# A change to a kernel

A Trainium2 kernel in Tile. Each change is traced through the code before it is run; then its result is given, and at the end why.

## The inputs

The reference program's inputs, by name, type and shape:

~~~text
x: float32 [4, 256, 256]
ctx_512: float32 [4, 64, 64]
g_xattn: float32 [4]
g_ffn: float32 [4]
L0_xattn_Wq: float32 [2048, 256]
L0_xattn_w_kc_q: float32 [16, 128, 192]
L0_xattn_w_kc_kv: float32 [16, 128, 64]
L0_xattn_W_qr: float32 [16, 192, 64]
L0_xattn_W_kr: float32 [16, 64, 64]
L0_xattn_Wo: float32 [256, 2048]
L0_ffn_gate_w: float32 [16, 256]
L0_ffn_gate_b: float32 [16]
L0_ffn_w1: float32 [16, 176, 256]
L0_ffn_b1: float32 [16, 176]
L0_ffn_w2: float32 [16, 256, 176]
L0_ffn_b2: float32 [16, 256]
L0_ffn_w3: float32 [16, 176, 256]
L0_ffn_b3: float32 [16, 176]
L0_ffn_ws1: float32 [352, 256]
L0_ffn_bs1: float32 [352]
L0_ffn_ws2: float32 [256, 352]
L0_ffn_bs2: float32 [256]
L0_ffn_ws3: float32 [352, 256]
L0_ffn_bs3: float32 [352]
L1_xattn_Wq: float32 [2048, 256]
L1_xattn_w_kc_q: float32 [16, 128, 192]
L1_xattn_w_kc_kv: float32 [16, 128, 64]
L1_xattn_W_qr: float32 [16, 192, 64]
L1_xattn_W_kr: float32 [16, 64, 64]
L1_xattn_Wo: float32 [256, 2048]
L1_ffn_w1: float32 [1024, 256]
L1_ffn_b1: float32 [1024]
L1_ffn_w2: float32 [256, 1024]
L1_ffn_b2: float32 [256]
L2_xattn_Wq: float32 [256, 256]
L2_xattn_Wkv_expand: float32 [512, 64]
L2_xattn_Wout: float32 [256, 256]
L2_ffn_weight: float32 [256, 256]
L2_ffn_bias: float32 [256]
L3_xattn_Wq: float32 [256, 256]
L3_xattn_Wkv_expand: float32 [512, 64]
L3_xattn_Wout: float32 [256, 256]
L3_ffn_gate_w: float32 [256, 8]
L3_ffn_w_gate_up: float32 [8, 256, 1024]
L3_ffn_w_down: float32 [8, 512, 256]
L3_ffn_shared_gate_up: float32 [256, 1024]
L3_ffn_shared_down: float32 [512, 256]
~~~

## The kernel

This version passes the check below. Parts that the changes do not touch are left out, as marked.

~~~python
from contextlib import ExitStack
import numpy as np
import concourse.bass as bass
import concourse.tile as tile
from concourse import mybir
from concourse.masks import make_identity
from concourse._compat import with_exitstack
F32 = mybir.dt.float32
BF16 = mybir.dt.bfloat16
F16 = mybir.dt.float16
I32 = mybir.dt.int32
U32 = mybir.dt.uint32
AF = mybir.ActivationFunctionType
ALU = mybir.AluOpType
AX = mybir.AxisListType
P = 128
B, S, D = 4, 256, 256
T = B * S
NT = T // P
TH = 512
NG = T // TH
TPG = TH // P
L, DC = 64, 64
NH, DK, CQ, CQH, R = 16, 128, 192, 96, 64
NP = NH // 2
EPS = 1e-5
NEG = -1e30
LOWEST = -3e38
TAKEN = 3e38
ROUND = 12582912.0
# ... lines 31 to 33 left out
PEK = 4
E3, F3 = 8, 512
K3 = 2
def _blocks(experts, keep):
    return (T * keep + experts * (P - 1)) // P
# ... lines 39 to 41 left out
BIG = E3 * W3
X0W = E0 * W0
HALF = 16384
NOWHERE = 16384.0
C_SLOTS = 3
@with_exitstack
def tile_flamingo(ctx: ExitStack, tc: tile.TileContext, a: dict, out: bass.AP):
    nc = tc.nc
    const = ctx.enter_context(tc.tile_pool(name="const", bufs=1))
    sb = ctx.enter_context(tc.tile_pool(name="sb", bufs=2))
    dram = ctx.enter_context(tc.tile_pool(name="dram", bufs=1, space=bass.MemoryType.DRAM))
    psum = ctx.enter_context(tc.tile_pool(name="psum", bufs=2, space=bass.MemoryType.PSUM))
    def ps_mm():
        return psum.tile([P, 512], F32, tag="mm", name="mm", bufs=4)
    def ps_wide():
        return psum.tile([P, 2, 512], F32, tag="wide", name="wide", bufs=2)
    def t4(shape, name, dtype=F32):
        return sb.tile(shape, dtype, tag="t4", name=name, bufs=6)
    def region(tag, cols, name):
        return sb.tile([P, cols], F32, tag=tag, name=name, bufs=1)
    class Carver:
        def __init__(self, *regions):
            self.left = list(regions)
        def __call__(self, shape, dtype=F32):
            n = int(np.prod(shape[1:]))
            words = n if dtype in (F32, I32) else (n + 1) // 2
            i = next(i for i, r in enumerate(self.left) if r.shape[1] >= words)
            cut = self.left[i][: shape[0], :words]
            self.left[i] = self.left[i][:, words:]
            if dtype != F32:
                cut = cut.bitcast(dtype)[:, :n]
            if len(shape) == 3:
                return cut.rearrange("p (a b) -> p a b", a=shape[1])
            if len(shape) == 4:
                return cut.rearrange("p (a b c) -> p a b c", a=shape[1], b=shape[2])
            return cut
    def small(shape, name, bufs=3):
        return sb.tile(shape, F32, tag=name, name=name, bufs=bufs)
    copies = [0]
    def evacuate(dst, src):
        copies[0] += 1
        if copies[0] % 2:
            nc.scalar.copy(dst, src)
        else:
            nc.vector.tensor_copy(dst, src)
    x = [const.tile([P, D], F32, tag=f"x{t}", name=f"x{t}") for t in range(NT)]
    big = const.tile([P, BIG], F32, tag="big", name="big")
    for t in range(NT):
        nc.sync.dma_start(out=x[t], in_=a["x"][t * P : (t + 1) * P, :])
    def constant(name, shape, src):
        c = const.tile(shape, F32, tag=name, name=name)
        nc.gpsimd.dma_start(out=c, in_=src)
        return c
    ctx2 = t4([P, B, DC], "ctx2")
    for j in range(2):
        nc.gpsimd.dma_start(out=ctx2[j * L : (j + 1) * L], in_=a["ctx"].rearrange("b l d -> l b d"))
    ropek = constant("ropek", [P, 2, DC], a["ropek"])
    gates = constant("gates", [P, 8], a["g"].partition_broadcast(P))
    ropeq = constant("ropeq", [CQH, 2, 2, S], a["ropeq"])
    gate0 = constant("gate0", [P, 2, E0], a["L0_gate"])
    gate0_b = constant("gate0_b", [P, E0], a["L0_gate_b"].partition_broadcast(P))
    b1_1 = constant("b1_1", [P, 8], a["L1_b1"])
    gate3 = constant("gate3", [P, 2, E3], a["L3_gate"])
    def output_bias(name, src):
        c = const.tile([P, D], F32, tag="b2", name=name)
        nc.gpsimd.dma_start(out=c[: src.shape[0]], in_=src)
        return c
    b2_0 = output_bias("b2_0", a["L0_b2"])[:X0]
    ident = const.tile([P, P], F32, tag="ident", name="ident")
    make_identity(nc, ident)
    ones = const.tile([P, P], F32, tag="ones", name="ones")
    nc.gpsimd.memset(ones, 1.0)
    eps = const.tile([P, 1], F32, tag="eps", name="eps")
    nc.gpsimd.memset(eps, EPS)
    causal = const.tile([P, L], F32, tag="causal", name="causal")
    nc.gpsimd.memset(causal, 0.0)
    nc.gpsimd.affine_select(
        out=causal, in_=causal, compare_op=ALU.is_ge, fill=NEG, base=0, pattern=[[-1, L]], channel_multiplier=1
    )
    heads = const.tile([P, 8], F32, tag="heads", name="heads")
    nc.gpsimd.memset(heads, 1.0)
    nc.gpsimd.affine_select(
        out=heads, in_=heads, compare_op=ALU.is_ge, fill=0.0, base=0, pattern=[[-16, 8]], channel_multiplier=1
    )
    nc.gpsimd.affine_select(
        out=heads, in_=heads, compare_op=ALU.is_ge, fill=0.0, base=15, pattern=[[16, 8]], channel_multiplier=-1
    )
    def counted(name, shape, pattern, dtype, base=0, channel=0):
        n = int(np.prod(shape[1:]))
        i = t4([P, n], "count", I32)
        nc.gpsimd.iota(i[: shape[0]], pattern=pattern, base=base, channel_multiplier=channel)
        c = const.tile([shape[0], n], dtype, tag=name, name=name)
        nc.vector.tensor_copy(c, i[: shape[0]])
        return c
    place = counted("place", [P, P], [[1, P]], F16)
    row1 = counted("row1", [P, 1], [[0, 1]], F32, base=1, channel=1)
    block = counted("block", [P, NB0], [[1, NB0]], F32)
    full = counted("full", [P, 8], [[P, 8]], F32)
    tile_of = counted("tile_of", [P, K0 * NT], [[1, K0 * NT]], F16)
    expert_of = counted("expert_of", [96, 1], [[0, 1]], F32, channel=1)
    for lo in (32, 64):
        nc.vector.tensor_scalar(expert_of[lo : lo + 32], expert_of[lo : lo + 32], float(lo), None, ALU.subtract)
    before = const.tile([P, P], F16, tag="before", name="before")
    nc.vector.tensor_scalar(before, place, row1, None, ALU.is_ge)
    ones16 = const.tile([P, P], F16, tag="ones16", name="ones16")
    nc.vector.memset(ones16, 1.0)
    upto = const.tile([P, E0, E0], F16, tag="upto", name="upto")
    nc.gpsimd.memset(upto, 1.0)
    nc.gpsimd.affine_select(
        out=upto, in_=upto, compare_op=ALU.is_ge, fill=0.0, base=0, pattern=[[1, E0], [-1, E0]], channel_multiplier=0
    )
    bias_t = t4([96, 2 * F0], "bias_t")
    nc.vector.memset(bias_t, 0.0)
    for lo in (0, 32, 64):
        nc.gpsimd.dma_start(out=bias_t[lo : lo + X0], in_=a["L0_b13"])
    bias_0 = const.tile([96, 2 * F0], BF16, tag="bias_0", name="bias_0")
    nc.vector.tensor_copy(bias_0, bias_t)
    for rows in (slice(32, 64), slice(64, 96), slice(64, 96)):
        nc.vector.tensor_tensor(bias_t[rows], bias_t[rows], bias_0[rows], ALU.subtract)
        nc.vector.tensor_copy(bias_0[rows], bias_t[rows])
    shared_is = const.tile([96, 2], BF16, tag="shared_is", name="shared_is")
    for j in range(2):
        nc.vector.tensor_scalar(shared_is[:, j : j + 1], expert_of, float(E0 + j), None, ALU.is_equal)
    def whole(src, parts=P):
        def load(w):
            nc.sync.dma_start(out=w[:parts, : src.shape[1]], in_=src)
        return load
    def halves(src, n):
        def load(w):
            nc.sync.dma_start(
                out=w[:, : n * src.shape[1]].rearrange("p (c f) -> p c f", c=n),
                in_=src.rearrange("(c p) f -> p c f", p=P),
            )
        return load
    def head_attention(layer, quant):
        def load(w):
            nc.sync.dma_start(out=w[:, :1024], in_=a[f"L{layer}_q_out"])
            nc.sync.dma_start(out=w[:DC, 1024:1536], in_=a[f"L{layer}_kv"])
            if quant:
                nc.sync.dma_start(
                    out=w[:, 1536:2048].rearrange("p (c d) -> p c d", c=2),
                    in_=a["L2_weight"].rearrange("(c p) d -> p c d", p=P),
                )
        return load
# ... lines 186 to 191 left out
    loads += [(f"L1_w{i}", whole(a[f"L1_w{i}"])) for i in (1, 2)]
    loads += [("L2", head_attention(2, True)), ("L3", head_attention(3, False))]
    loads += [("L3_sgu", halves(a["L3_shared_gate_up"], 2)), ("L3_sd", halves(a["L3_shared_down"], 4))]
    loaded: dict = {}
    at = [0, 0]
    def issue():
        while at[0] < len(loads) and at[0] - at[1] < C_SLOTS:
            name, load = loads[at[0]]
            w = sb.tile([P, 2048], F32, tag="C", name=f"w_{name}", bufs=C_SLOTS)
            load(w)
            loaded[name] = w
            at[0] += 1
    def used(name):
        del loaded[name]
        at[1] += 1
        issue()
    def load_experts0(lo, hi):
        w = big[:, lo * W0 : hi * W0].rearrange("p (e n) -> p e n", n=W0)
        for name, parts, at, n in (("w13", P, 0, W0U), ("w2", FC0, W0U, 2 * D)):
            nc.sync.dma_start(
                out=w[:parts, :, at : at + n],
                in_=a[f"L0_{name}"][:, lo * n : hi * n].rearrange("p (e n) -> p e n", n=n),
            )
    def load_experts3(lo, hi, after=None):
        for e in range(lo, hi):
            w = big[:, e * W3 : (e + 1) * W3]
            for name, at, n in (("w_gate_up", 0, 2), ("w_down", 4 * F3, 4)):
                src = a[f"L3_{name}"][e]
                ld = nc.sync.dma_start(
                    out=w[:, at : at + n * src.shape[1]].rearrange("p (c f) -> p c f", c=n),
                    in_=src.rearrange("(c p) f -> p c f", p=P),
                )
                if after is not None:
                    tc.add_manual_dep(
                        ld.ins,
                        after.ins.name,
                        mybir.DependencyInfo(mybir.DependencyClass.Sync, mybir.DependencyReason.DATA),
                        reason="not beside the sums' loads",
                    )
# ... lines 231 to 244 left out
    tg = const.tile([P, 8], F32, tag="tg", name="tg")
# ... lines 246 to 255 left out
    bd_v = const.tile([P, B, P], F32, tag="bd_v", name="bd_v")
    nc.gpsimd.memset(bd_v, 0.0)
    for j in range(2):
        rows = slice(j * L, (j + 1) * L)
        nc.vector.tensor_copy(bd_v[rows, :, j * DC : (j + 1) * DC], kvr[rows])
    bd_k = const.tile([P, B, P], F32, tag="bd_k", name="bd_k")
    ps = ps_mm()
# ... lines 263 to 265 left out
    ctxT = const.tile([DC, B, 2, L], F32, tag="ctxT", name="ctxT")
    ps = ps_mm()
# ... lines 268 to 270 left out
    def layernorm(g):
# ... lines 272 to 279 left out
        xn = []
        for i in range(TPG):
            n = sb.tile([P, D], F32, tag="xn", name="xn", bufs=6)
# ... lines 283 to 287 left out
    def transposed(tiles, dtype=F32):
        xT = sb.tile([P, 2, TH], dtype, tag="xT", name="xT", bufs=2)
        for c in range(2):
            ps = ps_mm()
            for i, n in enumerate(tiles):
                nc.tensor.transpose(ps[:, i * P : (i + 1) * P], n[:, c * P : (c + 1) * P], ident)
            evacuate(xT[:, c, :], ps)
        return xT
    def normalised():
        out = []
        for g in range(NG):
            xn = layernorm(g)
            out.append((transposed(xn), xn))
        return out
    def mm2(ps, w, xT):
        for c in range(2):
            nc.tensor.matmul(ps, w(c), xT[:, c, :], start=(c == 0), stop=(c == 1))
    def softmax_inplace(e, src):
        groups, n = e.shape[1], e.shape[2]
        mx = sb.tile([P, 16], F32, tag="mx", name="mx", bufs=3)[:, :groups]
        sm = sb.tile([P, 16], F32, tag="sm", name="sm", bufs=3)[:, :groups]
        nc.vector.tensor_reduce(mx, src, AX.X, ALU.max)
        nc.vector.tensor_tensor(e, src, mx.unsqueeze(2).to_broadcast([P, groups, n]), ALU.subtract)
        nc.scalar.activation(e, e, AF.Exp)
        nc.vector.tensor_reduce(sm, e, AX.X, ALU.add)
        nc.vector.reciprocal(sm, sm)
        nc.gpsimd.tensor_tensor(e, e, sm.unsqueeze(2).to_broadcast([P, groups, n]), ALU.mult)
    def transposed_pairs(e):
        aT = t4([P, NP, P], "attnT")
        ev = e.rearrange("p h l -> p (h l)")
        for half in range(2):
            ps = ps_mm()
            for i in range(4):
                pr = half * 4 + i
                nc.tensor.transpose(ps[:, i * P : (i + 1) * P], ev[:, pr * P : (pr + 1) * P], ident)
            evacuate(aT[:, half * 4 : half * 4 + 4, :].rearrange("p i t -> p (i t)"), ps)
        return aT
    def gated_add(t, ps, gate):
        nc.vector.scalar_tensor_tensor(x[t], ps, gate, x[t], ALU.mult, ALU.add)
    def in_turn(n, first, second):
        pending = None
        for i in range(n):
            made = first(i)
            if pending is not None:
                second(i - 1, pending)
            pending = made
        second(n - 1, pending)
    def fold_scores(w_rk, done=lambda: None):
        wqk = sb.tile([CQH, NH, 2, DC], F32, tag="wqk", name="wqk", bufs=1)
        rT = w_rk[:, : NP * CQ].rearrange("r (h q) -> r h q", h=NP)
        kT = w_rk[:, NP * CQ : NP * (CQ + DC)].rearrange("r (h d) -> r h d", h=NP)
# ... lines 339 to 358 left out
    def fold_output(w_kv, parts):
        wvo = sb.tile([P, NP, D], F32, tag="wvo", name="wvo", bufs=1)
        kv = w_kv.rearrange("k (h d) -> k h d", h=NH)
# ... lines 362 to 382 left out
    def at_once(steps):
        while True:
            try:
                next(steps)
            except StopIteration as end:
                return end.value
    def streamed(name, cols, n):
        return [
            lambda i=i: (loaded[f"{name}{i}"][:, :cols], n, lambda: used(f"{name}{i}")) for i in range(2)
        ]
    def latents():
        t = big[:, HALF:].rearrange("p (g r t) -> p g r t", g=NG, r=NP)
        return [t[:, g] for g in range(NG)]
    def latent_attend(qcT, wvo, gate):
        def scores(t):
            g, i = divmod(t, TPG)
            ps = ps_wide()
            for pr in range(NP):
                nc.tensor.matmul(
                    ps[:, pr // 4, (pr % 4) * P : (pr % 4 + 1) * P],
                    qcT[g][:, pr, i * P : (i + 1) * P],
                    bd_k[:, t // 2, :],
                    start=True,
                    stop=True,
                )
            e = t4([P, NH, L], "attn")
            softmax_inplace(e, ps.rearrange("p a (h l) -> p (a h) l", l=L))
            return e
        def attend(t, e):
            aT = transposed_pairs(e)
            cT = t4([P, NP, P], "ctxTok")
            for half in range(2):
                rows = slice(half * 4, half * 4 + 4)
                ps = ps_mm()
                nc.tensor.matmul(
                    ps, bd_v[:, t // 2, :], aT[:, rows, :].rearrange("p i t -> p (i t)"), start=True, stop=True
                )
                evacuate(cT[:, rows, :].rearrange("p i t -> p (i t)"), ps)
            ps = ps_mm()
            for pr in range(NP):
                nc.tensor.matmul(ps[:, :D], cT[:, pr, :], wvo[:, pr, :], start=(pr == 0), stop=(pr == NP - 1))
            gated_add(t, ps[:, :D], gate)
        in_turn(NT, scores, attend)
    def attention0(gate):
        xT = [x for x, _ in normalised()]
        w_kc = w_kc0.rearrange("k (h q) -> k h q", h=NH)
# ... lines 429 to 434 left out
        def queries(u):
            pr, g, j = units[u]
            h = 2 * pr + j
            ps = ps_mm()
            mm2(ps, lambda c: w_q0[:, c, h * DK : (h + 1) * DK], xT[g])
            qT = t4([DK, TH], "qT")
            nc.scalar.copy(qT, ps)
            made[u] = qT
        def rotated(u):
# ... lines 444 to 451 left out
            for k in range(2):
                m = t4([CQH, 2, TH], f"rope{k}")
                for s in range(2):
                    table = ropeq[:, k, s : s + 1, :].to_broadcast([CQH, TH // S, S])
                    nc.vector.tensor_tensor(
                        m[:, s, :].rearrange("q (b t) -> q b t", t=S),
# ... lines 458 to 460 left out
                    )
                halves.append(m)
            qr = rotations[u // 2 % 2][:CQH, j]
            nc.gpsimd.tensor_tensor(qr[:, 0, :], halves[0][:, 0, :], halves[0][:, 1, :], ALU.subtract)
            nc.gpsimd.tensor_tensor(qr[:, 1, :], halves[1][:, 0, :], halves[1][:, 1, :], ALU.add)
        def to_latent(u):
            pr, g, _ = units[u]
            ps = ps_mm()
            for s in range(2):
                for j in range(2):
                    nc.tensor.matmul(
                        ps[j * DC : (j + 1) * DC, :],
                        wqk[:, 2 * pr + j, s, :],
                        rotations[u // 2 % 2][:CQH, j, s, :],
                        start=(s == 0),
                        stop=(s == 1),
                    )
            nc.scalar.copy(qcT[g][:, pr, :], ps)
        wqk = None
        for u in range(len(units) + 2):
            if u < len(units):
                queries(u)
            if 1 <= u <= len(units):
                rotated(u - 1)
            if wqk is None:
                wqk = at_once(fold_scores(w_rk0))
            if u >= 3 and u % 2:
                to_latent(u - 3)
        wvo = at_once(fold_output(w_kv0, [lambda: (w_o0, NH, lambda: None)]))
        for e in (0, 4, 8):
            load_experts0(e, e + 4)
        latent_attend(qcT, wvo, gate)
        load_experts0(12, 16)
    def fold1():
        wqk = yield from fold_scores(loaded["L1_rk"], lambda: used("L1_rk"))
        folded = t4([DK, NH, DC], "folded")
        for h8 in range(2):
            w_kcT = loaded[f"L1_qk{h8}"][:CQH].rearrange("q (h s k) -> q h s k", h=NP, s=2)
            ps = ps_mm()
            for i in range(NP):
                for s in range(2):
                    nc.tensor.matmul(
                        ps[:, i * DC : (i + 1) * DC],
                        w_kcT[:, i, s, :],
                        wqk[:, h8 * NP + i, s, :],
                        start=(s == 0),
                        stop=(s == 1),
                    )
            evacuate(folded[:, h8 * NP : (h8 + 1) * NP, :].rearrange("k h d -> k (h d)"), ps)
            used(f"L1_qk{h8}")
            yield
        weff = region("weff", 2048, "weff").rearrange("p (c n) -> p c n", c=2)
        for h8 in range(2):
            w_q = loaded[f"L1_wq{h8}"].rearrange("k (h d) -> k h d", h=NP)
            for c in range(2):
                ps = ps_mm()
                for i in range(NP):
                    nc.tensor.matmul(
                        ps[:, i * DC : (i + 1) * DC],
                        w_q[:, i, c * P : (c + 1) * P],
                        folded[:, h8 * NP + i, :],
                        start=True,
                        stop=True,
                    )
                evacuate(weff[:, c, h8 * 512 : (h8 + 1) * 512], ps)
                if c:
                    used(f"L1_wq{h8}")
                yield
        wvo = yield from fold_output(loaded["L1_kv"][:, : NH * DC], streamed("L1_wo", 2048, NP))
        used("L1_kv")
        return weff, wvo
    def attention1(gate):
        weff, wvo = kept.pop("fold1")
        xT = [x for x, _ in normalised()]
        qcT = latents()
        for g in range(NG):
            for pr in range(NP):
                ps = ps_mm()
                mm2(ps, lambda c: weff[:, c, pr * P : (pr + 1) * P], xT[g])
                evacuate(qcT[g][:, pr, :], ps)
        latent_attend(qcT, wvo, gate)
    def attention23(layer, gate):
        w = loaded[f"L{layer}"]
        w_q = w[:, :512].rearrange("p (c o) -> p c o", c=2)
        w_o = w[:, 512:1024].rearrange("p (c o) -> p c o", c=2)
        w_kv = w[:DC, 1024:1536]
        kbd = [region(tag, B * 8 * L, "kbd").rearrange("p (b h l) -> p b h l", b=B, h=8) for tag in ("wqk", "wvo")]
        for half in range(2):
            ps = ps_mm()
            nc.tensor.matmul(
                ps[:, : B * L].rearrange("p (b l) -> p b l", b=B),
                w_kv[:, half * P : (half + 1) * P],
                ctxT[:, :, 0, :],
                start=True,
                stop=True,
            )
            kT = t4([P, B, L], "kT")
            evacuate(kT.rearrange("p b l -> p (b l)"), ps[:, : B * L])
            for b in range(B):
                nc.gpsimd.tensor_tensor(
                    kbd[half][:, b],
                    kT[:, b : b + 1, :].to_broadcast([P, 8, L]),
                    heads.unsqueeze(2).to_broadcast([P, 8, L]),
                    ALU.mult,
                )
        vbd = sb.tile([P, B, NP, 2, 16], F32, tag="weff", name="vbd", bufs=1)
        nc.gpsimd.memset(vbd, 0.0)
        for b in range(B):
            ps = ps_mm()
            nc.tensor.matmul(
                ps[:, :D], ctxT[:, b].rearrange("d j l -> d (j l)"), w_kv[:, D : 2 * D], start=True, stop=True
            )
            psv = ps[:, :D].rearrange("p (r j d) -> p r j d", r=NP, j=2)
            for j in range(2):
                rows = slice(j * L, (j + 1) * L)
                evacuate(vbd[rows, b, :, j, :], psv[rows, :, j, :])
        xT = [x for x, _ in normalised()]
        qT = []
        for g in range(NG):
            q = t4([P, 2, TH], "qT")
            for half in range(2):
                ps = ps_mm()
                mm2(ps, lambda c: w_q[:, c, half * P : (half + 1) * P], xT[g])
                nc.scalar.mul(q[:, half, :], ps, 0.25)
            qT.append(q)
        def scores(t):
            g, i = divmod(t, TPG)
            ps = ps_wide()
            for half in range(2):
                nc.tensor.matmul(
                    ps[:, half, :],
                    qT[g][:, half, i * P : (i + 1) * P],
                    kbd[half][:, t // 2].rearrange("p h l -> p (h l)"),
                    start=True,
                    stop=True,
                )
            e = t4([P, NH, L], "attn")
            src = ps.rearrange("p a (h l) -> p (a h) l", l=L)
            if t % 2 == 0:
                nc.vector.tensor_tensor(e, src, causal.unsqueeze(1).to_broadcast([P, NH, L]), ALU.add)
                src = e
            softmax_inplace(e, src)
            return e
        def attend(t, e):
            aT = transposed_pairs(e)
            ps = ps_mm()
            for pr in range(NP):
                half, r = divmod(pr, 4)
                nc.tensor.matmul(
                    ps[r * 32 : (r + 1) * 32, half * P : (half + 1) * P],
                    vbd[:, t // 2, pr].rearrange("p j d -> p (j d)"),
                    aT[:, pr, :],
                    start=True,
                    stop=True,
                    tile_position=(0, r * 32),
                )
            cT = t4([P, 2, P], "ctxTok")
            evacuate(cT.rearrange("p h t -> p (h t)"), ps[:, : 2 * P])
            ps = ps_mm()
            for half in range(2):
                nc.tensor.matmul(ps[:, :D], cT[:, half, :], w_o[:, half, :], start=(half == 0), stop=(half == 1))
            gated_add(t, ps[:, :D], gate)
        in_turn(NT, scores, attend)
        if layer == 3:
            used("L3")
    def chosen(xT, w, n, keep, bias, gate, extra, cut):
        lg = ps_mm()
        for t in range(NT):
            g, i = divmod(t, TPG)
            for c in range(2):
                nc.tensor.matmul(
                    lg[:, t * n : (t + 1) * n], xT[g][:, c, i * P : (i + 1) * P], w[:, c, :], start=(c == 0), stop=(c == 1)
                )
        probs = cut([P, NT, n])
        softmax_inplace(probs, lg[:, : NT * n].rearrange("p (t e) -> p t e", e=n))
        yield
        m = n + 8 - keep
        ranked = cut([P, NT, m])
        nc.vector.memset(ranked[:, :, n:], LOWEST)
        if bias is None:
            nc.vector.tensor_copy(ranked[:, :, :n], probs)
        else:
            nc.vector.tensor_tensor(
                ranked[:, :, :n], probs, bias.unsqueeze(1).to_broadcast([P, NT, n]), ALU.add
            )
        top = cut([P, NT, 8])
        for t in range(NT):
            nc.vector.max(top[:, t, :], ranked[:, t, :n])
        nc.vector.memset(top[:, :, keep:], LOWEST)
        taken = cut([P, NT, m])
        for t in range(NT):
            nc.vector.match_replace(
                out=taken[:, t, :], in_to_replace=top[:, t, :], in_values=ranked[:, t, :], imm_value=TAKEN
            )
        yield
        mask = cut([P, NT, n])
        nc.vector.tensor_tensor(mask, taken[:, :, :n], ranked[:, :, :n], ALU.not_equal)
        cw = sb.tile([P, NT, X0], F32, tag="cw", name="cw", bufs=1)[:, :, : n + extra]
        if extra:
            nc.gpsimd.memset(cw[:, :, n:], 1.0)
        nc.vector.tensor_tensor(cw[:, :, :n], mask, probs, ALU.mult)
        if bias is None:
            total = small([P, NT], "total", 1)
            nc.vector.tensor_reduce(total, top[:, :, :keep], AX.X, ALU.add)
            nc.vector.reciprocal(total, total)
            nc.vector.tensor_tensor(
                cw[:, :, :n], cw[:, :, :n], total.unsqueeze(2).to_broadcast([P, NT, n]), ALU.mult
            )
        nc.vector.tensor_scalar(cw, cw, gate, None, ALU.mult)
        yield
        return cw, mask
    def placed(cw, mask, n, keep, nb, stride, cut, keeping):
        order = [cut([P, NT, 8 + n]) for _ in range(2)]
        for o in order:
            nc.gpsimd.memset(o[:, :, :8], 0.0)
        nc.vector.tensor_copy(order[0][:, :, 8:], mask)
        m16 = cut([P, NT + 1, n], F16)
        nc.vector.memset(m16[:, NT, :], 0.0)
        nc.vector.tensor_copy(m16[:, :NT, :], mask)
        ps = ps_mm()
        pos_ps = ps[:, : (NT + 1) * n].rearrange("p (t e) -> p t e", e=n)
        nc.tensor.matmul(pos_ps, before, m16, start=True, stop=False)
        for j in range(1, NT + 1):
            nc.tensor.matmul(pos_ps[:, j:, :], ones16, m16[:, : NT + 1 - j, :], start=False, stop=(j == NT))
        step, at = 1, 0
        while step < n:
            a_, b_ = order[at], order[1 - at]
            nc.vector.tensor_tensor(b_[:, :, 8:], a_[:, :, 8:], a_[:, :, 8 - step : 8 - step + n], ALU.add)
            step, at = 2 * step, 1 - at
        rank = cut([P, NT, n])
        nc.vector.tensor_tensor(rank, order[at][:, :, 8:], mask, ALU.mult)
        yield
        pos = cut([P, NT + 1, n])
        nc.vector.tensor_copy(pos, pos_ps)
        own = cut([P, keep, NT * n])
        per = own.rearrange("p k m -> p (k m)")[:, : n * n].rearrange("p (a b) -> p a b", a=n)
# ... lines 697 to 699 left out
        nc.vector.tensor_tensor(
            per[:, :, :8],
            pos[:, NT, :].unsqueeze(2).to_broadcast([P, n, 8]),
            full.unsqueeze(1).to_broadcast([P, n, 8]),
            ALU.is_gt,
        )
        nc.vector.tensor_reduce(nblocks, per[:, :, :8], AX.X, ALU.add)
        nc.vector.tensor_tensor(
            per, nblocks.unsqueeze(1).to_broadcast([P, n, n]), upto[:, :n, :n], ALU.mult
        )
        nc.vector.tensor_reduce(ends, per, AX.X, ALU.add)
        nc.vector.tensor_tensor(first, ends, nblocks, ALU.subtract)
        place_of = cut([P, NT, n])
        nc.vector.scalar_tensor_tensor(
            place_of, first.unsqueeze(1).to_broadcast([P, NT, n]), float(P), pos[:, :NT, :], ALU.mult, ALU.add
        )
        yield
# ... lines 717 to 730 left out
        ps = ps_mm()
        src = ps[:, : 2 * nb]
# ... lines 733 to 761 left out
        row = cut([P, nb])
# ... lines 763 to 792 left out
    def finish_of(gen, out):
        out.append((yield from gen))
    def stored(normal, name):
        xd = dram.tile([T, D], F32, tag=name, name=name)
        for g, xn in enumerate(normal):
            for i, n in enumerate(xn):
                t = g * TPG + i
                nc.sync.dma_start(out=xd[t * P : (t + 1) * P, :], in_=n)
        return xd
    class Experts:
        def __init__(self, route, xd, keep, nb, stride, width, chunk, group, w, bias, hTs, between):
            self.gather, self.scatter, self.expert, self.offset, self.weight = route
            self.xd, self.keep, self.nb, self.stride = xd, keep, nb, stride
            self.width, self.chunk, self.n = width, chunk, width // chunk
            self.group, self.w, self.bias, self.hTs = group, w, bias, hTs
            self.z = dram.tile([keep * T, D], F32, tag=f"z{group}", name=f"z{group}")
            self.between = between
            self.ring = [sb.tile([P, 4, D], F32, tag="xT", name="ring", bufs=2) for _ in range(2)]
            self.scatters: list = []
            self.xs: dict = {}
            self.at: dict = {}
            self.st: dict = {}
        def fetch(self, b):
            if b >= self.nb:
                return
            xs = sb.tile([P, D], F32, tag="xn", name="xs", bufs=6)
            nc.gpsimd.indirect_dma_start(
                out=xs,
                out_offset=None,
                in_=self.xd,
                in_offset=bass.IndirectOffsetOnAxis(ap=self.gather[:, b : b + 1].bitcast(U32), axis=0),
            )
            self.xs[b] = xs
        def turn(self, b):
            st = t4([P, 1024], "blk")
            ps = ps_mm()
            for c in range(2):
                nc.tensor.transpose(ps[:, c * P : (c + 1) * P], self.xs[b][:, c * P : (c + 1) * P], ident)
            del self.xs[b]
            nc.vector.tensor_copy(st[:, :D], ps[:, :D])
            self.st[b] = st
            self.at[b] = nc.tensor.value_load(
                self.offset[0:1, b : b + 1], min_val=0, max_val=self.stride * (self.w.shape[1] // self.stride - 1)
            )
# ... lines 837 to 866 left out
        def turn_hidden(self, b):
            st, f = self.st[b], self.chunk
            ps = ps_mm()
            for j in range(self.n):
                nc.tensor.transpose(ps[:f, j * P : (j + 1) * P], st[:, D + j * f : D + (j + 1) * f], ident)
            hT = self.hTs(st, b)
            nc.scalar.copy(hT, ps[:f, : self.n * P])
            self.st[b] = st, hT
# ... lines 875 to 916 left out
        def combine(self, t, chunk, diag, more=None):
# ... lines 918 to 921 left out
            for lo in range(0, self.keep, chunk):
                zt = t4([P, chunk, D], "zt")
                ld = nc.sync.dma_start(out=zt, in_=rows[t][:, lo : lo + chunk, :])
                for s in self.scatters:
                    tc.add_manual_dep(
# ... lines 927 to 941 left out
    def in_three(n, first, second, third):
        for i in range(n + 2):
            for k, f in enumerate((first, second, third)):
                if 0 <= i - k < n:
                    f(i - k)
    def ffn0(gate):
        normal = normalised()
        xT = [xt for xt, _ in normal]
# ... lines 950 to 953 left out
        def routing():
            cw, mask = yield from chosen(xT, gate0, E0, K0, gate0_b, gate, 2, cut)
            route.append(cw)
            route.append((yield from placed(cw, mask, E0, K0, NB0, W0, cut, places)))
# ... lines 958 to 980 left out
        def turn(t):
            ps = ps_mm()
            for j in range(4):
                nc.tensor.transpose(ps[:FC0, j * P : (j + 1) * P], held[t][:, j * FC0 : (j + 1) * FC0], ident)
            nc.scalar.copy(held[t][:FC0, 512:], ps[:FC0])
            next(steps, None)
        def down(t):
            hT = held.pop(t)[:FC0, 512:]
            ps = ps_mm()
            for j in range(4):
                nc.tensor.matmul(
                    ps[:, :D], hT[:, j * P : (j + 1) * P], s2[:, j // 2, j % 2, :], start=(j == 0), stop=(j == 3)
                )
            gated_add(t, ps[:, :D], gate)
        in_three(NT, up, turn, down)
        for _ in steps:
# ... lines 997 to 1003 left out
        def hTs(st, b):
            return st[:FC0, 432:688]
# ... lines 1006 to 1008 left out
        def between(i):
            if i % 4 == 3 and not ended:
                try:
                    next(fold)
                except StopIteration as end:
                    ended.append(end.value)
            if 8 <= i < 8 + PEK * NT:
                k, t = divmod(i - 8, NT)
                nc.vector.tensor_scalar(diags[:, k, t, :], ident, placing[4][:, k, t : t + 1], None, ALU.mult)
# ... lines 1018 to 1020 left out
        for t in range(NT):
            def bias(ps):
                pt = ps_mm()
                nc.tensor.transpose(pt[:X0, :P], cw[:, t, :], ident)
                cwT = sb.tile([P, D], F32, tag="xn", name="cwT", bufs=6)[:X0, :P]
                nc.scalar.copy(cwT, pt[:X0, :P])
                nc.tensor.matmul(ps, cwT, b2_0, start=True, stop=False)
                return True
            done = moe.combine(t, 3, {k: diags[:, k, t, :] for k in range(PEK)}, bias)
        load_experts3(0, 5, done)
    def ffn3(gate):
        normal = normalised()
        xT = [xt for xt, _ in normal]
# ... lines 1034 to 1036 left out
        def routing():
            cw, mask = yield from chosen(xT, gate3, E3, K3, None, gate, 0, cut)
            route.append((yield from placed(cw, mask, E3, K3, NB3, W3, cut, cut)))
# ... lines 1040 to 1044 left out
        def up(t):
            g, i = divmod(t, TPG)
            ps = ps_wide()
            for c in range(2):
                for k in range(2):
                    nc.tensor.matmul(
                        ps[:, k, :], xT[g][:, c, i * P : (i + 1) * P], gu[:, c, k, :], start=(c == 0), stop=(c == 1)
                    )
            st = t4([P, 1024], "shared")
            s = st[:, :F3]
            nc.scalar.activation(s, ps[:, 0, :], AF.Silu)
# ... lines 1056 to 1058 left out
        def turn(t):
            ps = ps_mm()
            for j in range(4):
                nc.tensor.transpose(ps[:, j * P : (j + 1) * P], held[t][:, j * P : (j + 1) * P], ident)
            nc.scalar.copy(held[t][:, 512:], ps)
            next(steps, None)
        def down(t):
            hT = held.pop(t)[:, 512:]
            ps = ps_mm()
            for j in range(4):
                nc.tensor.matmul(ps[:, :D], hT[:, j * P : (j + 1) * P], dn[:, j, :], start=(j == 0), stop=(j == 3))
            gated_add(t, ps[:, :D], gate)
        in_three(NT, up, turn, down)
        for _ in steps:
            pass
        used("L3_sgu")
        used("L3_sd")
        hidden = region("wvo", 2048, "hidden3")
        def hTs(st, b):
            return hidden[:, (b % 4) * 512 : (b % 4 + 1) * 512]
        moe = Experts(route[0], xd, K3, NB3, W3, F3, P, "z3", big, None, hTs, lambda i: None)
        moe.run()
        for t in range(NT):
            moe.combine(t, K3, {})
    def ffn1(gate):
        b2_1 = output_bias("b2_1", a["L1_b2"].partition_broadcast(P))
        n = D * 1024
        sums = small([P, 2], "sums", 1)
        for k in range(2):
            part = small([P, 16], "part", 2)
            nc.vector.tensor_reduce(
                part,
                loaded[f"L1_w{k + 1}"].rearrange("p (a b) -> p a b", a=16),
                AX.X,
                ALU.add,
                apply_absolute_value=True,
            )
            nc.vector.tensor_reduce(sums[:, k : k + 1], part, AX.X, ALU.add)
        ps = ps_mm()
        nc.tensor.matmul(ps[:, :2], ones, sums, start=True, stop=True)
        thr = small([P, 2], "thr", 1)
        nthr = small([P, 2], "nthr", 1)
        nc.vector.tensor_scalar(thr, ps[:, :2], 1.0 / n, 0.7, ALU.mult, ALU.mult)
        nc.vector.tensor_scalar(nthr, thr, -1.0, None, ALU.mult)
        quant = []
        for k, tag in enumerate(("wqk", "wvo")):
            q = sb.tile([P, 2048], F32, tag=tag, name=f"w{k + 1}q", bufs=1)
            v = loaded[f"L1_w{k + 1}"]
            nc.vector.tensor_scalar(q, v, nthr[:, k : k + 1], None, ALU.is_le)
            nc.vector.scalar_tensor_tensor(q, v, thr[:, k : k + 1], q, ALU.is_ge, ALU.subtract)
            quant.append(q)
            used(f"L1_w{k + 1}")
        w1 = quant[0].rearrange("p (c f) -> p c f", c=2)
        w2 = quant[1].rearrange("p (f o) -> p f o", f=8)
        xT = [x for x, _ in normalised()]
        hidden = latents()
        def up(g):
            h = hidden[g]
            for f in range(8):
                ps = ps_mm()
                mm2(ps, lambda c: w1[:, c, f * P : (f + 1) * P], xT[g])
                nc.scalar.activation(h[:, f, :], ps, AF.Gelu, bias=b1_1[:, f : f + 1])
            return h
        def down(g, h):
            for i in range(TPG):
                ps = ps_mm()
                for f in range(8):
                    nc.tensor.matmul(
                        ps[:, :D], h[:, f, i * P : (i + 1) * P], w2[:, f, :], start=(f == 0), stop=(f == 7)
                    )
                y = sb.tile([P, D], F32, tag="xn", name="y", bufs=6)
                nc.vector.tensor_tensor(y, ps[:, :D], b2_1, ALU.add)
                gated_add(g * TPG + i, y, gate)
        in_turn(NG, up, down)
        load_experts3(5, E3)
    def quantised(q, v, inv):
        nc.vector.tensor_scalar(q, v, inv, ROUND, ALU.mult, ALU.add)
        nc.vector.tensor_scalar(q, q, ROUND, 127.0, ALU.subtract, ALU.min)
        nc.vector.tensor_scalar(q, q, -128.0, None, ALU.max)
    def ffn2(gate):
        bias_2 = output_bias("bias_2", a["L2_bias"].partition_broadcast(P))
        w = loaded["L2"][:, 1536:2048].rearrange("p (c d) -> p c d", c=2)
        ws = small([P, 2], "ws", 1)
        inv = small([P, 2], "wsi", 1)
        nc.vector.tensor_reduce(ws, w, AX.X, ALU.max, apply_absolute_value=True)
        nc.vector.tensor_scalar(ws, ws, 1e-8, 1.0 / 127.0, ALU.max, ALU.mult)
        nc.vector.reciprocal(inv, ws)
        wq = t4([P, 2, D], "wq")
        diag = t4([P, 2, P], "diag")
        for c in range(2):
            quantised(wq[:, c, :], w[:, c, :], inv[:, c : c + 1])
            nc.vector.tensor_scalar(diag[:, c, :], ident, ws[:, c : c + 1], None, ALU.mult)
        used("L2")
        wqT = t4([P, 2, D], "wqT", BF16)
        ps = ps_mm()
        for d in range(2):
            for c in range(2):
                nc.tensor.transpose(
                    ps[:, d * D + c * P : d * D + (c + 1) * P], wq[:, c, d * P : (d + 1) * P], ident
                )
        evacuate(wqT.rearrange("p d o -> p (d o)"), ps)
        wsb = t4([P, D], "wsb")
        ps = ps_mm()
        nc.tensor.matmul(ps[:, :D], ones, diag.rearrange("p c o -> p (c o)"), start=True, stop=True)
        evacuate(wsb, ps[:, :D])
        for g in range(NG):
            xn = layernorm(g)
            xs = small([P, TPG], "xs")
            xi = small([P, TPG], "xi")
            for i, n in enumerate(xn):
                nc.vector.tensor_reduce(xs[:, i : i + 1], n, AX.X, ALU.max, apply_absolute_value=True)
            nc.vector.tensor_scalar(xs, xs, 1.0 / 127.0, 1e-12, ALU.mult, ALU.max)
            nc.vector.reciprocal(xi, xs)
            for i, n in enumerate(xn):
                quantised(n, n, xi[:, i : i + 1])
            xqT = transposed(xn, BF16)
            for i in range(TPG):
                ps = ps_mm()
                for d in range(2):
                    nc.tensor.matmul(
                        ps[:, :D], xqT[:, d, i * P : (i + 1) * P], wqT[:, d, :], start=(d == 0), stop=(d == 1)
                    )
                y = sb.tile([P, D], F32, tag="xn", name="y", bufs=6)
                nc.vector.scalar_tensor_tensor(y, ps[:, :D], xs[:, i : i + 1], wsb, ALU.mult, ALU.mult)
                nc.vector.tensor_tensor(y, y, bias_2, ALU.add)
                gated_add(g * TPG + i, y, gate)
    steps = [
        attention0,
        ffn0,
        attention1,
        ffn1,
        lambda gate: attention23(2, gate),
        ffn2,
        lambda gate: attention23(3, gate),
        ffn3,
    ]
    kept: dict = {}
    for i, step in enumerate(steps):
        k = 4 * (i % 2) + i // 2
        step(tg[:, k : k + 1])
    for t in range(NT):
        nc.sync.dma_start(out=out[t * P : (t + 1) * P, :], in_=x[t])
def _rope(length, dim):
    f32 = np.float32
    inv = f32(1.0) / np.power(f32(10000.0), np.arange(0, dim, 2, dtype=f32) / f32(dim))
    f = np.arange(length, dtype=f32)[:, None] * inv[None, :].astype(f32)
    return np.repeat(np.sin(f), 2, axis=-1), np.repeat(np.cos(f), 2, axis=-1)
def _halves(w):
    return w.reshape(2, P, -1).transpose(1, 0, 2).reshape(P, -1)
def _layout(i):
    a = {
        "x": i["x"].reshape(T, D),
        "ctx": i["ctx_512"],
        "g": np.concatenate([i["g_xattn"], i["g_ffn"]]),
    }
    sin, cos = _rope(S, CQ)
    sin, cos = sin.T.reshape(2, CQH, S), cos.T.reshape(2, CQH, S)
    a["ropeq"] = np.stack([np.stack([cos[0], sin[0]]), np.stack([sin[1], cos[1]])]).transpose(2, 0, 1, 3)
    sin, cos = _rope(L, DC)
    sin = np.concatenate([-sin[:, : DC // 2], sin[:, DC // 2 :]], axis=1)
    a["ropek"] = np.tile(np.stack([cos, sin], axis=1), (2, 1, 1))
    for n in (0, 1):
# ... lines 1221 to 1224 left out
        )
        kv = w["w_kc_kv"].transpose(1, 0, 2).reshape(DK, -1)
        wo = w["Wo"].T.reshape(NH, DK, D).transpose(1, 0, 2).reshape(DK, -1)
        if n == 0:
            a["L0_rk"], a["L0_kv"], a["L0_wo"] = rk, kv, wo
            a["L0_kc"] = w["w_kc_q"].transpose(1, 0, 2).reshape(DK, -1)
            a["L0_wq"] = _halves(w["Wq"].T)
        else:
            a["L1_rk"], a["L1_kv"] = rk, kv
            a["L1_wo"] = wo.reshape(DK, 2, -1).transpose(1, 0, 2)
            qk = w["w_kc_q"].reshape(NH, DK, 2, CQH).transpose(3, 0, 2, 1).reshape(CQH, 2, -1)
            a["L1_qk"] = qk.transpose(1, 0, 2)
            a["L1_wq"] = w["Wq"].reshape(NH, DK, D).transpose(1, 0, 2).reshape(DK, 2, -1).transpose(1, 0, 2)
    f = {k: i[f"L0_ffn_{k}"] for k in ("w1", "b1", "w2", "b2", "w3", "b3", "ws1", "bs1", "ws2", "bs2", "ws3", "bs3")}
    a["L0_gate"] = _halves(i["L0_ffn_gate_w"].T).reshape(P, 2, E0)
# ... lines 1240 to 1266 left out
def kernel(**inputs):
    import concourse.bacc as bacc
    from concourse.bass_utils import run_bass_kernel_spmd
    nc = bacc.Bacc("TRN2", target_bir_lowering=False, num_devices=1)
    arrays = _layout({k: np.asarray(v) for k, v in inputs.items()})
    arrays = {f"in_{k}": v for k, v in arrays.items()}
    aps = {
        k[3:]: nc.dram_tensor(k, v.shape, mybir.dt.from_np(v.dtype), kind="ExternalInput").ap()
        for k, v in arrays.items()
    }
    out = nc.dram_tensor("out_dram", (T, D), F32, kind="ExternalOutput").ap()
# ... lines 1278 to 1282 left out
~~~

## The check

Each version is built for the chip and then run in the instruction-level simulator with its race detector on. The run must end, and the outputs must be finite and agree with the reference within bounds. A version can fail by a data race, a semaphore race, a deadlock, NaN or inf, wrong values, a read of memory that it has not written, or a refusal by the build. The simulator fills memory that was never written with NaN and refuses most reads of bytes that still belong to an earlier tile. Tile gives a tile its slot at its first write; tiles of one tag take their slots in the order in which the code first writes them, while other ready work may be reordered; a deadlock over slots is found when the kernel is built. The race detector takes semaphore waits and drains, with what follows from them, as order. Queue order serves between TensorE's matmuls and transposes, except in the row-tile case below; on another engine it does not order a compute instruction's write after an earlier compute instruction's read, whatever the distance. It also counts as data races, when nothing orders them, two engines on one PSUM bank and 32-partition quadrant, reads included; two matmuls from different row tiles of one tiling mode into one bank and quadrant; and two Pool instructions in which different Q7 cores both read or both write the same 16 partitions, the cores being counted from each operand's start partition. A wait on an engine's compute instruction covers its earlier compute instructions. Most reads of SBUF or PSUM bytes last written under another tensor's name are refused, padding included.

## Change 1, to the kernel above

~~~diff
--- before.py
+++ after.py
@@ -77,6 +77,7 @@
             return cut
     def small(shape, name, bufs=3):
         return sb.tile(shape, F32, tag=name, name=name, bufs=bufs)
+    kept: dict = {}
     copies = [0]
     def evacuate(dst, src):
         copies[0] += 1
@@ -118,6 +119,10 @@
     nc.gpsimd.affine_select(
         out=causal, in_=causal, compare_op=ALU.is_ge, fill=NEG, base=0, pattern=[[-1, L]], channel_multiplier=1
     )
+    causal16 = const.tile([P, L], BF16, tag="causal16", name="causal16")
+    nc.vector.tensor_copy(causal16, causal)
+    ident16 = const.tile([P, P], BF16, tag="ident16", name="ident16")
+    nc.vector.tensor_copy(ident16, ident)
     heads = const.tile([P, 8], F32, tag="heads", name="heads")
     nc.gpsimd.memset(heads, 1.0)
     nc.gpsimd.affine_select(
@@ -126,6 +131,12 @@
     nc.gpsimd.affine_select(
         out=heads, in_=heads, compare_op=ALU.is_ge, fill=0.0, base=15, pattern=[[16, 8]], channel_multiplier=-1
     )
+    parity = const.tile([P, 2], F32, tag="parity", name="parity")
+    nc.vector.tensor_reduce(parity, heads.rearrange("p (r j) -> p j r", j=2), AX.X, ALU.add)
+    own_sum = const.tile([P, 2, 16], F32, tag="own_sum", name="own_sum")
+    nc.gpsimd.memset(own_sum, 0.0)
+    for j in range(2):
+        nc.gpsimd.memset(own_sum[j * L : (j + 1) * L, j, :], 1.0)
     def counted(name, shape, pattern, dtype, base=0, channel=0):
         n = int(np.prod(shape[1:]))
         i = t4([P, n], "count", I32)
@@ -539,32 +550,18 @@
                 mm2(ps, lambda c: weff[:, c, pr * P : (pr + 1) * P], xT[g])
                 evacuate(qcT[g][:, pr, :], ps)
         latent_attend(qcT, wvo, gate)
-    def attention23(layer, gate):
-        w = loaded[f"L{layer}"]
-        w_q = w[:, :512].rearrange("p (c o) -> p c o", c=2)
-        w_o = w[:, 512:1024].rearrange("p (c o) -> p c o", c=2)
-        w_kv = w[:DC, 1024:1536]
-        kbd = [region(tag, B * 8 * L, "kbd").rearrange("p (b h l) -> p b h l", b=B, h=8) for tag in ("wqk", "wvo")]
+    def keys_values(layer, tag):
+        w_kv = loaded[f"L{layer}"][:DC, 1024:1536]
+        both = region(tag, 2048, f"kv{layer}")
+        kbd = both[:, :1024].rearrange("p (h b j l) -> p h b j l", h=2, b=B, j=2)
+        vbd = both[:, 1024:].rearrange("p (b r j d) -> p b r j d", b=B, r=NP, j=2)
+        nc.gpsimd.memset(both[:, 1024:], 0.0)
         for half in range(2):
             ps = ps_mm()
-            nc.tensor.matmul(
-                ps[:, : B * L].rearrange("p (b l) -> p b l", b=B),
-                w_kv[:, half * P : (half + 1) * P],
-                ctxT[:, :, 0, :],
-                start=True,
-                stop=True,
-            )
-            kT = t4([P, B, L], "kT")
-            evacuate(kT.rearrange("p b l -> p (b l)"), ps[:, : B * L])
-            for b in range(B):
-                nc.gpsimd.tensor_tensor(
-                    kbd[half][:, b],
-                    kT[:, b : b + 1, :].to_broadcast([P, 8, L]),
-                    heads.unsqueeze(2).to_broadcast([P, 8, L]),
-                    ALU.mult,
-                )
-        vbd = sb.tile([P, B, NP, 2, 16], F32, tag="weff", name="vbd", bufs=1)
-        nc.gpsimd.memset(vbd, 0.0)
+            kT = ps[:, : B * L].rearrange("p (b l) -> p b l", b=B)
+            nc.tensor.matmul(kT, w_kv[:, half * P : (half + 1) * P], ctxT[:, :, 0, :], start=True, stop=True)
+            for j in range(2):
+                nc.vector.tensor_scalar(kbd[:, half, :, j, :], kT, parity[:, j : j + 1], None, ALU.mult)
         for b in range(B):
             ps = ps_mm()
             nc.tensor.matmul(
@@ -574,53 +571,81 @@
             for j in range(2):
                 rows = slice(j * L, (j + 1) * L)
                 evacuate(vbd[rows, b, :, j, :], psv[rows, :, j, :])
+        kept[layer] = kbd, vbd
+    def attention23(layer, gate):
+        kbd, vbd = kept.pop(layer)
+        w = loaded[f"L{layer}"]
+        w_q = w[:, :512].rearrange("p (c o) -> p c o", c=2)
+        w_o = w[:, 512:1024].rearrange("p (c o) -> p c o", c=2)
         xT = [x for x, _ in normalised()]
-        qT = []
+        qT = region("wvo", 2048, "qT").rearrange("p (g h t) -> p g h t", g=NG, h=2)
         for g in range(NG):
-            q = t4([P, 2, TH], "qT")
             for half in range(2):
                 ps = ps_mm()
                 mm2(ps, lambda c: w_q[:, c, half * P : (half + 1) * P], xT[g])
-                nc.scalar.mul(q[:, half, :], ps, 0.25)
-            qT.append(q)
+                nc.scalar.mul(qT[:, g, half, :], ps, 0.25)
         def scores(t):
             g, i = divmod(t, TPG)
             ps = ps_wide()
-            for half in range(2):
+            masked = t % 2 == 0
+            if masked:
+                for half in range(2):
+                    nc.tensor.matmul(
+                        ps[:, half, :].rearrange("p (h l) -> p h l", l=L),
+                        ident16,
+                        causal16.unsqueeze(1).to_broadcast([P, 8, L]),
+                        start=True,
+                        stop=False,
+                    )
+            for k in range(NP):
+                half, r = (k + k // 4) % 2, k % 4
+                rows = slice(r * 32, (r + 1) * 32)
                 nc.tensor.matmul(
-                    ps[:, half, :],
-                    qT[g][:, half, i * P : (i + 1) * P],
-                    kbd[half][:, t // 2].rearrange("p h l -> p (h l)"),
-                    start=True,
+                    ps[:, half, r * P : (r + 1) * P],
+                    qT[rows, g, half, i * P : (i + 1) * P],
+                    kbd[rows, half, t // 2].rearrange("p j l -> p (j l)"),
+                    start=not masked,
                     stop=True,
+                    tile_position=(r * 32, 0),
                 )
             e = t4([P, NH, L], "attn")
             src = ps.rearrange("p a (h l) -> p (a h) l", l=L)
-            if t % 2 == 0:
-                nc.vector.tensor_tensor(e, src, causal.unsqueeze(1).to_broadcast([P, NH, L]), ALU.add)
-                src = e
-            softmax_inplace(e, src)
+            mx = small([P, NH], "mx")
+            nc.vector.tensor_reduce(mx, src, AX.X, ALU.max)
+            nc.vector.tensor_scalar(mx, mx, -1.0, None, ALU.mult)
+            for h in range(NH):
+                nc.scalar.activation(e[:, h, :], src[:, h, :], AF.Exp, bias=mx[:, h : h + 1])
             return e
         def attend(t, e):
             aT = transposed_pairs(e)
             ps = ps_mm()
-            for pr in range(NP):
-                half, r = divmod(pr, 4)
+            for at, values in ((0, vbd[:, t // 2]), (2 * P, None)):
+                for pr in range(NP):
+                    half, r = divmod(pr, 4)
+                    v = own_sum if values is None else values[:, pr]
+                    nc.tensor.matmul(
+                        ps[r * 32 : (r + 1) * 32, at + half * P : at + (half + 1) * P],
+                        v.rearrange("p j d -> p (j d)"),
+                        aT[:, pr, :],
+                        start=True,
+                        stop=True,
+                        tile_position=(0, r * 32),
+                    )
+            cT = sb.tile([P, 2 * P], F32, tag="xn", name="ctxTok", bufs=6)
+            nc.vector.reciprocal(cT, ps[:, 2 * P :])
+            nc.vector.tensor_tensor(cT, ps[:, : 2 * P], cT, ALU.mult)
+            ps = ps_mm()
+            for half in range(2):
                 nc.tensor.matmul(
-                    ps[r * 32 : (r + 1) * 32, half * P : (half + 1) * P],
-                    vbd[:, t // 2, pr].rearrange("p j d -> p (j d)"),
-                    aT[:, pr, :],
-                    start=True,
-                    stop=True,
-                    tile_position=(0, r * 32),
+                    ps[:, :D], cT[:, half * P : (half + 1) * P], w_o[:, half, :], start=(half == 0), stop=(half == 1)
                 )
-            cT = t4([P, 2, P], "ctxTok")
-            evacuate(cT.rearrange("p h t -> p (h t)"), ps[:, : 2 * P])
-            ps = ps_mm()
-            for half in range(2):
-                nc.tensor.matmul(ps[:, :D], cT[:, half, :], w_o[:, half, :], start=(half == 0), stop=(half == 1))
             gated_add(t, ps[:, :D], gate)
-        in_turn(NT, scores, attend)
+        made = {}
+        for i in range(NT + 2):
+            if i < NT:
+                made[i] = scores(i)
+            if i >= 2:
+                attend(i - 2, made.pop(i - 2))
         if layer == 3:
             used("L3")
     def chosen(xT, w, n, keep, bias, gate, extra, cut):
@@ -1129,7 +1154,9 @@
                 y = sb.tile([P, D], F32, tag="xn", name="y", bufs=6)
                 nc.vector.tensor_tensor(y, ps[:, :D], b2_1, ALU.add)
                 gated_add(g * TPG + i, y, gate)
+        keys_values(2, "weff")
         in_turn(NG, up, down)
+        keys_values(3, "wqk")
         load_experts3(5, E3)
     def quantised(q, v, inv):
         nc.vector.tensor_scalar(q, v, inv, ROUND, ALU.mult, ALU.add)
@@ -1192,7 +1219,6 @@
         lambda gate: attention23(3, gate),
         ffn3,
     ]
-    kept: dict = {}
     for i, step in enumerate(steps):
         k = 4 * (i % 2) + i // 2
         step(tg[:, k : k + 1])
~~~

### Trace

1. The hunks in order.
- `kept` moves up; no memory.
- New constants `causal16` [128, 64] and `ident16` [128, 128], BF16, VectorE copies.
- New constants `parity` [128, 2] and `own_sum` [128, 2, 16].
- `keys_values` is split off: one `region` of 2048 columns holds `kbd` and `vbd`; PSUM tag "mm".
- `attention23`: `qT` moves to tag "wvo". `scores` seeds the mask by matmul, then issues eight row-tiled matmuls into a "wide" tile. The softmax becomes per-head `Exp`. `attend` gains sum matmuls and a `cT` of tag "xn". The loop runs two tiles ahead.
- `ffn1` calls `keys_values(2, "weff")` and `keys_values(3, "wqk")`.
- The old `kept` line is removed.

2. New constants. `causal16` and `ident16` are written whole after their sources. NEG = -1e30 is finite in BF16, which keeps the fp32 exponent range. `heads[p, h]` is 1 for h = p // 16, so `parity[p, j]` is 1 where (p // 16) % 2 == j: partition 0 gives j = 0, partition 16 gives j = 1, partition 127 gives j = 1. `own_sum` is zeroed on all partitions, then set on 0-63 and on 64-127. Do different Q7 cores write the same 16 partitions? For j = 1 the start partition is 64, so core 0 writes partitions 64-79, which core 4 wrote in the full memset. The bytes overlap the full memset, so Tile tracks a write after a write. The j = 0 and j = 1 memsets touch disjoint partitions, which closes that pair.

3. Are the weights present when `keys_values` runs? C_SLOTS is 3 and the printed order is L1_w1, L1_w2, L2, L3, L3_sgu, L3_sd. After `used("L1_w1")` and `used("L1_w2")`, three loads are outstanding: L2, L3, L3_sgu. Both `loaded["L2"]` and `loaded["L3"]` exist. `head_attention` writes `w[:DC, 1024:1536]`, exactly the `w_kv` slice. The earlier entries of `loads` (lines 186 to 191) are left out.

4. Slots with `bufs=1`.
- "weff": the last readers of `weff` are the `mm2` calls of `attention1`, before `ffn1`. `kv2` takes the slot and keeps it through layer 2.
- "wqk": `w1q` is read in `up(0)` and `up(1)`; `kv3` is written after `in_turn(NG, up, down)` and kept through layer 3. `attention23` no longer allocates this tag.
- "wvo": `w2q`, `qT` of layer 2, `qT` of layer 3, `hidden3`, each dead before the next is written.
Lines 1034 to 1036 of `ffn3`, where its `cut` is made, are left out; they come after `attention23(3)`. No cycle shows in the printed lines.

5. Coverage of `both`. `kbd[:, half, :, j, :]` for 2 × 2 values covers 2·4·2·64 = 1024 columns. `vbd` holds 4·8·2·16 = 1024 columns and is zeroed whole first. The `tensor_scalar` has one PSUM tensor input and an SBUF pointer scalar from partition 0, which is legal. `qT` is 2·2·512 = 2048 columns, all written by the four `nc.scalar.mul`. Every read finds bytes written under the tile's own name.

6. The row-tiled score matmuls. `ps_wide` is [128, 2, 512] fp32, so `ps[:, 0]` is one 2 KiB bank and `ps[:, 1]` the next. Both operands have 32 partitions from r·32, the position is `(r * 32, 0)`, and the output `ps[:, half, r * P : (r + 1) * P]` spans all 128 partitions, so all four quadrants. With `half, r = (k + k // 4) % 2, k % 4`:
- k = 0: bank 0, row tile 0, columns 0-127
- k = 1: bank 1, row tile 1, columns 128-255
- k = 2: bank 0, row tile 2, columns 256-383
- k = 3: bank 1, row tile 3, columns 384-511
- k = 4: bank 1, row tile 0, columns 0-127
- k = 5: bank 0, row tile 1
- k = 6: bank 1, row tile 2
- k = 7: bank 0, row tile 3
All eight (half, r) pairs occur once. Bank 0 receives row tiles 0, 2, 1, 3 and bank 1 receives 1, 3, 0, 2.

7. Does anything order k = 0 against k = 2, or k = 3 against k = 4? All eight share one tiling mode, 32 rows by 128 columns. The Trainium skill, "PSUM — Partial Sum Buffer", states that different row tiles cannot access one bank at the same time, that software must synchronise them, and that such writes into one bank and quadrant raise the collision error. The alternation of banks only puts one matmul between k = 0 and k = 2, and k = 3 and k = 4 hit bank 1 back to back. The Trainium skill, "TensorE: Matmul & The Clock Gate", states that row-tiled matmuls run concurrently, starting about 4 ns apart, so a spacer separates nothing. The column ranges are disjoint, so no data dependency joins them. Their inputs `qT[rows, 0, half]` and `kbd` come from earlier instructions of other engines, and such waits say nothing about the completion of the previous matmul. Tile gives two TensorE instructions queue order only, and the check does not accept queue order across row tiles. The diff has no drain or separate PSUM tile here. The pair is unordered, first at t = 0 of layer 2, and again for every t up to 7 in both layers.

8. Written-bits. For even t the seed matmul with `start=True` writes all 512 columns of each bank and sets their bits; the score matmuls with `start=False` add onto the mask. For odd t each has `start=True`, which clears bits and keeps data, and nothing accumulates. The repeated `stop=True` has no effect on the chip; the Trainium skill does not say how the builder treats it. The sums would be right if the writes were ordered.

9. Softmax. Column half·512 + r·128 + j·64 + l is head 8·half + 2r + j, the old layout. Key 0 is never masked (p - 0 ≥ 0), so `mx` is finite. VectorE reads both banks for `mx`, and each `Exp` depends on `mx` through its bias, which orders ScalarE after that read.

10. `attend`. The sixteen matmuls are column tiles, `(0, r * 32)`, with full 128-row operands, so queue order serves. Values fill columns 0-255 and sums columns 256-511 of one bank on all quadrants. Each sum holds an exp(0) = 1 term, so the reciprocal is finite. Both readers are VectorE with one PSUM input each.

11. Slot counts. At i = 2 the "attn" tiles 0, 1, 2 are live plus `aT`: four of six "t4" slots, with `qT`, `kT` and `cT` gone from that tag. A "wide" tile is freed by its `Exp` reads, and `attend` needs no "wide" tile, so two suffice. Added constants are 128 + 256 + 8 + 128 = 520 bytes per partition; the total cannot be formed from the printed lines.

12. Weighing. Slots, coverage and arithmetic close. A refusal by the build, for space or for the broadcast moving operand, remains possible but is not shown by any printed line. The fault of step 7 holds on every schedule: matmuls of different row tiles write one PSUM bank and quadrant with no wait between them. The forecast is a data race, reported at the first `scores` call of layer 2.

Verdict before the run: it fails with a data race (chance of passing: 6 in 100).

### Result

The version failed with a data race.

~~~text
PsumBankConflict: PSUM bank conflict (core 0): PE WRITE(wide_5283) and the earlier PE WRITE(wide_5283) both use PSUM bank 6, partitions 0-31, and nothing orders them: the earlier instruction is PE instruction #1946 and engine PE is only synchronized with PE instructions through #1941. PSUM collision: two Tensor Engine matmuls from different row tiles (stationary operands at SBUF partitions 0 and 64, tiling mode 32x128) write the same PSUM bank quadrant (partitions 0-127 and 0-127) without ordering. The PE array runs different row tiles of one tiling mode concurrently; on trn2 this is NRT error 1004 (PSUM_COLLISION) at 4 or more fp32 columns per matmul and silently wrong sums at 1-2 columns.
Prior Instruction I-5286 :  PE Matmult wait:S[Activation_49]>=344 out=[dt.float32@wide_5283_set:[[1024, 128], [1, 128]]] in=[dt.float32@kv2_4974_set:[[2048, 32], [1, 128]], dt.float32@qT_5266_set:[[2048, 32], [1, 128]]] start_tensor_calc=False stop_tensor_calc=True tile_size=(32, 128) tile_position=(0, 0) 
Current Instruction I-5288 :  PE Matmult out=[dt.float32@wide_5283_set+256:[[1024, 128], [1, 128]]] in=[dt.float32@kv2_4974_set+131072:[[2048, 32], [1, 128]], dt.float32@qT_5266_set+131072:[[2048, 32], [1, 128]]] start_tensor_calc=False stop_tensor_calc=True tile_size=(32, 128) tile_position=(64, 0) 
~~~

## Trying a fix

Step 7 found this. I-5286, tile position (0, 0), is its k = 0 and I-5288, position (64, 0) at offset +256, its k = 2, both in bank 6 of `wide_5283`. The repair gives each row tile its own bank.

~~~diff
--- before.py
+++ after.py
@@ -587,20 +587,21 @@
         def scores(t):
             g, i = divmod(t, TPG)
-            ps = ps_wide()
+            wides = [ps_wide() for _ in range(2)]
+            banks = [wide[:, a, : 2 * P] for wide in wides for a in range(2)]
             masked = t % 2 == 0
             if masked:
-                for half in range(2):
+                for bank in banks:
                     nc.tensor.matmul(
-                        ps[:, half, :].rearrange("p (h l) -> p h l", l=L),
+                        bank.rearrange("p (h l) -> p h l", l=L),
                         ident16,
-                        causal16.unsqueeze(1).to_broadcast([P, 8, L]),
+                        causal16.unsqueeze(1).to_broadcast([P, 4, L]),
                         start=True,
                         stop=False,
                     )
             for k in range(NP):
-                half, r = (k + k // 4) % 2, k % 4
+                half, r = divmod(k, 4)
                 rows = slice(r * 32, (r + 1) * 32)
                 nc.tensor.matmul(
-                    ps[:, half, r * P : (r + 1) * P],
+                    banks[r][:, half * P : (half + 1) * P],
                     qT[rows, g, half, i * P : (i + 1) * P],
                     kbd[rows, half, t // 2].rearrange("p j l -> p (j l)"),
@@ -610,10 +611,12 @@
                 )
             e = t4([P, NH, L], "attn")
-            src = ps.rearrange("p a (h l) -> p (a h) l", l=L)
+            src = [bank.rearrange("p (h l) -> p h l", l=L) for bank in banks]
             mx = small([P, NH], "mx")
-            nc.vector.tensor_reduce(mx, src, AX.X, ALU.max)
+            for r in range(4):
+                nc.vector.tensor_reduce(mx[:, r * 4 : (r + 1) * 4], src[r], AX.X, ALU.max)
             nc.vector.tensor_scalar(mx, mx, -1.0, None, ALU.mult)
             for h in range(NH):
-                nc.scalar.activation(e[:, h, :], src[:, h, :], AF.Exp, bias=mx[:, h : h + 1])
+                r, m = h % 8 // 2, h // 8 * 2 + h % 2
+                nc.scalar.activation(e[:, h, :], src[r][:, m, :], AF.Exp, bias=mx[:, r * 4 + m : r * 4 + m + 1])
             return e
         def attend(t, e):
~~~

Bank r now receives score matmuls of row tile r alone, in columns 0-255. Both "wide" slots serve one t; the next t waits for its `Exp` reads, which need no later "wide" tile, so no slot cycle appears. Head 8·half + 2r + j reads entry 2·half + j of bank r. PSUM and SBUF totals stay unchanged. The remaining risk is a later fault in `attend` or layer 3 that the first stop hid. Chance of passing: 83 in 100.

The patched version stopped with an error in the simulator.

~~~text
RuntimeError: I-5293: start=False matmul into wide_5283 outside an open accumulation group in that PSUM bank (none started, already stopped, or the data belongs to another group): missing start=True?
~~~

### A second try, on top of the first

The collision is gone, and a fault that it hid now shows. At even t the seed opens one group in each bank with `start=True, stop=False`. The score matmul of half 0 carries `stop=True` and closes it, so the one of half 1, with `start=not masked` False, finds no open group. Counting on from `wide_5283`, with a number for the second "wide" tile, four seeds and k = 0 to 3, I-5293 is likely k = 4: row tile 0, half 1, bank 0 of that tile. The change's unconditional `stop=True` set this off; its original banks took four such matmuls after one seed. The repair must stop a masked bank's group only at its last matmul, half 1. At odd t each matmul starts and stops its own group.

~~~diff
--- before.py
+++ after.py
@@ -607,5 +607,5 @@
                     kbd[rows, half, t // 2].rearrange("p j l -> p (j l)"),
                     start=not masked,
-                    stop=True,
+                    stop=not masked or half == 1,
                     tile_position=(r * 32, 0),
                 )
~~~

Each masked bank now runs seed, half 0, half 1 as one group, stopped once, before VectorE reads it. In `placed`, `pos_ps` already passes with a last matmul that stops on part of the group's columns and a read of all of them. The two score matmuls of a bank share a row tile, so queue order serves. What remains is a fault in `attend` or a later step that neither run reached. Chance of passing: 84 in 100.

The patched version passed the check.

The run confirms both repairs together on the check, not on a chip. The patch cures the collision: bank r receives score matmuls of row tile r only, and the row tiling stays. It gives up an overlap: both "wide" slots now serve one t, so the score matmuls of t + 1 wait for the `Exp` reads of t. The first forecast placed the remaining risk "in `attend` or layer 3"; the second fault lay in `scores` itself.

## Why change 1 failed

The rule, in the message and in the Trainium skill, "PSUM — Partial Sum Buffer": different row tiles of one tiling mode must not write one bank and quadrant unsynchronised. At 128 columns per matmul a chip would likely raise error 1004 (not run). The original score matmuls used full 128-row operands, one to each bank. The second fault's rule is the simulator's, as its message puts it: each of these `start=False` matmuls needs an open group in its bank.

The trace in hindsight. Step 7 decided it, on the table of step 6. In the reported tile, the table's "bank 0" is physical bank 6.

The build accepted the space and the broadcast `causal16` operand, which step 12 had left open. The collision of k = 3 with k = 4 was not reached.

Step 8 left open how the builder treats the repeated `stop=True`. The build let it pass, but the simulator refused the next `start=False` matmul in the bank, so ordering the writes alone would not have passed the check. What step 8 says of the chip is untouched by that: there the repeated `stop=True` has no effect, so the second repair only satisfies the simulator, while the first removes the fault that a chip would meet.

Step 3 rested on the left-out earlier entries of `loads`, and step 4 on the left-out `cut` of `ffn3`; both said so.

To carry over. When a matmul is split into row tiles, list the PSUM bank and quadrants that each tile writes. Two row tiles of one tiling mode on one bank and quadrant conflict unless ordered; a wait, an explicit drain or separate banks cure this; disjoint columns or a matmul of that mode placed between them give no order. Where several matmuls add onto one seed in a bank, set `stop=True` only on the last.
